# A change to a kernel

A Trainium2 kernel in raw Bass for eight cores. Each change is traced through the code before it is run; then its result is given, and at the end why.

## The inputs

From the reference program:

~~~python
kernel_name = 'mk_sandwich_d1_jaxref_1024_6cc695'
def setup_inputs(seed: int = 0):
    np.random.seed(seed)
    _w = jnp.asarray
    def _L0_attn_setup():
        import jax, jax.numpy as jnp
        import numpy as np
        D_MODEL = 1024
        N_HEADS = 16
        D_HEAD = D_MODEL // N_HEADS
        EPS = 1e-06
        def _phi(x):
            return jax.nn.elu(x) + 1.0
        key = jax.random.key(seed)
        k1, k2, k3 = jax.random.split(key, 3)
        x = jax.random.normal(k1, (4, 4096, D_MODEL), dtype=jnp.float32)
        s = 1.0 / np.sqrt(D_MODEL)
        w_qkv = jax.random.uniform(k2, (3 * D_MODEL, D_MODEL), minval=-s, maxval=s, dtype=jnp.float32)
        w_out = jax.random.uniform(k3, (D_MODEL, D_MODEL), minval=-s, maxval=s, dtype=jnp.float32)
        return {'x': x, 'w_qkv': w_qkv, 'w_out': w_out}
    _L0_attn_in = _L0_attn_setup()
    def _L0_ffn_setup():
        import math
        import jax, jax.numpy as jnp
        import numpy as np
        B, T, D = (4, 4096, 1024)
        H = 16
        HD = D // H
        CAP = int(4096 * 0.125)
        DFF = int(D * 4 * 2 / 3)
        EPS = 1e-06
        def rmsnorm(x, g):
            return x * jax.lax.rsqrt(jnp.mean(x * x, axis=-1, keepdims=True) + EPS) * g
        key = jax.random.key(seed)
        ks = jax.random.split(key, 9)
        s = lambda k, shape: jax.random.normal(k, shape, jnp.float32) * 0.02
        return {'x': jax.random.normal(ks[0], (B, T, D), jnp.float32), 'w_router': s(ks[1], (D,)), 'W_qkv': s(ks[2], (3 * D, D)), 'W_out': s(ks[3], (D, D)), 'g1': jnp.ones((D,), jnp.float32), 'g2': jnp.ones((D,), jnp.float32), 'W1': s(ks[4], (DFF, D)), 'W2': s(ks[5], (DFF, D)), 'W3': s(ks[6], (D, DFF))}
    _L0_ffn_in = _L0_ffn_setup()
    _d = {
        "L0_attn_x": _L0_attn_in["x"],
        "L0_attn_w_qkv": _L0_attn_in["w_qkv"],
        "L0_attn_w_out": _L0_attn_in["w_out"],
        "L0_ffn_w_router": _L0_ffn_in["w_router"],
        "L0_ffn_W_qkv": _L0_ffn_in["W_qkv"],
        "L0_ffn_W_out": _L0_ffn_in["W_out"],
        "L0_ffn_g1": _L0_ffn_in["g1"],
        "L0_ffn_g2": _L0_ffn_in["g2"],
        "L0_ffn_W1": _L0_ffn_in["W1"],
        "L0_ffn_W2": _L0_ffn_in["W2"],
        "L0_ffn_W3": _L0_ffn_in["W3"],
    }
    _x0 = _d["L0_attn_x"]
    _d["L0_attn_x"] = jax.random.normal(jax.random.fold_in(jax.random.key(seed), 1), (16, 2048, 1024), dtype=_x0.dtype)
    del _x0
    return _d
~~~

## The kernel

This version passes the check below. Parts that the changes do not touch are left out, as marked.

~~~python
import contextlib
import numpy as np
import ml_dtypes
import concourse.bass as bass
import concourse.mybir as mybir
from concourse.bass_utils import run_bass_kernel_spmd
from concourse.bass_core_rust import IndirectOffsetOnAxis
F32 = mybir.dt.float32
BF16 = mybir.dt.bfloat16
U32 = mybir.dt.uint32
F16 = mybir.dt.float16
ALU = mybir.AluOpType
ACT = mybir.ActivationFunctionType
AX = mybir.AxisListType
D = 1024
L = 2048
T = 16
DFF = 2730
NFFC = 22
NB = 2
NTI = NB * T
EPS_LN = 1e-5
EPS_RMS = 1e-6
EPS_DEN = 1e-6
NBLK = NTI // 4
ROUNDS = ((0, 1, 2), (3, 4, 5), (6, 7))
LAG_J, LAG_W, LAG_Z, LAG_Y = 4, 5, 6, 7
NPER = NTI + LAG_Y
SW = 5
M_X, R_3, G_A, S_W = 0, 2, 3, 4
FIRST_PICK, LAST_PICK = 24, 27
KOFF = (0, 512, 896, 1152)
MAXROUNDS = ((0, 1), (2,), (3,))
EXPROUNDS = ((0,), (1,), (2, 3))
N_W12 = 2 * NFFC
W12_SLOTS = 18
JUNK = 1024
NXB = 4
XR = 3
FIRST_QKV = [(kind, 0, p) for p in range(8) for kind in ("fq", "fk")] + [("fv", 0, g) for g in range(8)]
def dense_of(u):
    blk, t = divmod(u, 4)
# ... lines 43 to 49 stand in the diff
        return order + [("v", blk, t, 0), ("v", blk, t, 1)]
    return [FIRST_QKV[i] for i in ((0,), (1,), (2,), (3,), (4, 5), (6, 7), ())[u - NTI]]
def x_of(u):
    if u < 6:
        return ((), (4, 5), (6, 7), (), (), (8, 9))[u]
    return (u + 4,) if u + 4 < NTI else ()
def first_of(u):
    return {30: (0, 1), 31: (2, 3)}.get(u, ())
def ring_order():
    order = [("xt", n) for n in range(4)]
    for u in range(NPER):
        g = dense_of(u)
        j, w = u - LAG_J, u - LAG_W
        order += g[0:1]
        if 0 <= w < NTI:
            order.append(("ot", w))
        order += g[1:2]
        if 0 <= w < NTI:
            order.append(("wo", w, 0))
        order += g[2:4]
        if 0 <= w < NTI:
            order.append(("wo", w, 1))
        order += [("xt", n) for n in x_of(u)]
        for t in first_of(u):
            order.append(("h1", 0, t))
        order += g[4:5]
        if 0 <= j + 1 < NTI:
            order.append(("kt", j + 1))
        order += g[5:6]
    return order
def phi_no(key):
    kind, blk, p = key
    return 16 * blk + 2 * p + (kind == "k")
def v_no(key):
    return 8 * key[1] + 2 * key[2] + key[3]
def ffn_order():
    order = [(0, 0), (1, 0), (2, 0)]
    for c in range(NFFC):
        order.append((c, 1))
        if c + 3 < NFFC:
            order.append((c + 3, 0))
    return order
def beside_max(p):
# ... lines 93 to 97 left out
def select_ring():
    order = FIRST_QKV[8:] + [("nt", 0)] + [("h1", 1, t) for t in range(4)]
    for p in range(1, 8):
        order += second_qk(p)[0:2]
        if p >= 2:
            order.append(("fo", 0, p - 2))
        order += second_qk(p)[2:3]
    order += [("fv", 1, 0), ("fo", 0, 6), ("fv", 1, 1), ("fo", 0, 7)]
    for p in range(2, 8):
        order += [("fv", 1, p), ("op", 0, p - 2)]
    order += [("op", 0, 6), ("op", 0, 7), ("nt", 1)]
    for p in range(8):
        if p < 4:
            order.append(("h2", 0, p))
        if p >= 2:
            order.append(("fo", 1, p - 2))
    order += [("fo", 1, 6), ("fo", 1, 7), ("op", 1, 0), ("op", 1, 1)]
    for t in range(1, 4):
        order += [("op", 1, 2 * t), ("op", 1, 2 * t + 1), ("h2", 1, t - 1)]
    return order + [("h2", 1, 3)]
def score_order():
    order = []
    for kind, b in (("mx", 0), ("ex", 0), ("mx", 1), ("ex", 1)):
        order += [(kind, b, p, r) for p in range(8) for r in range(3)]
    return order
def build_program():
# ... lines 124 to 129 left out
    fwq_in = nc.dram_tensor("fwq", [8, 128, 1024], F32, kind="ExternalInput")
    fwk_in = nc.dram_tensor("fwk", [8, 128, 1024], F32, kind="ExternalInput")
# ... lines 132 to 135 left out
    wr_in = nc.dram_tensor("wr_in", [128, D], F32, kind="ExternalInput")
    g12_in = nc.dram_tensor("g12_in", [128, 16], F32, kind="ExternalInput")
    c_identb = nc.dram_tensor("c_identb", [128, 128], BF16, kind="ExternalInput")
    c_triu = nc.dram_tensor("c_triu", [128, 128], BF16, kind="ExternalInput")
    c_low = nc.dram_tensor("c_low", [128, 128], BF16, kind="ExternalInput")
    c_negq = nc.dram_tensor("c_negq", [128, 128], BF16, kind="ExternalInput")
    c_negk = nc.dram_tensor("c_negk", [128, 128], BF16, kind="ExternalInput")
    c_tiles = nc.dram_tensor("c_tiles", [128, 16], F32, kind="ExternalInput")
    c_iota = nc.dram_tensor("c_iota", [128, 512], F16, kind="ExternalInput")
    c_idpc = nc.dram_tensor("c_idpc", [128, 32], BF16, kind="ExternalInput")
    c_pick = nc.dram_tensor("c_pick", [128, 1024], BF16, kind="ExternalInput")
    c_identf = nc.dram_tensor("c_identf", [128, 128], F32, kind="ExternalInput")
    out = nc.dram_tensor("out", [NB, L, D], F32, kind="ExternalOutput")
    kept_scr = [nc.dram_tensor(f"kept_scr{b}", [128, T * SW], F32) for b in range(NB)]
    with contextlib.ExitStack() as ctx:
# ... lines 151 to 158 left out
        identf = sbt("identf", [128, 128], F32)
        triu = sbt("triu", [128, 128], BF16)
        low = sbt("low", [128, 128], BF16)
# ... lines 162 to 165 left out
        tiles = sbt("tiles", [128, T], F32)
        iota = sbt("iota", [128, 512], F16)
# ... lines 168 to 170 left out
        nsumw = sbt("nsumw", [128, 1], F32)
# ... lines 172 to 225 left out
        wq = wts_tensor("wq", [128, 8, 8, 128], BF16)
        wk = wts_tensor("wk", [128, 8, 8, 128], BF16)
# ... lines 228 to 239 left out
        wrbc = tkt("wrbc", [128, 1024], F32)
# ... lines 241 to 257 left out
        ld_ident, ld_const, ld_late, ld_pick = sem("ld_ident"), sem("ld_const"), sem("ld_late"), sem("ld_pick")
# ... lines 259 to 295 left out
        po = pa_ctx.enter_context(nc.psum_tensor("po", [128, 512], F32))
# ... lines 297 to 301 left out
        pv = ps_ctx.enter_context(nc.psum_tensor("pv", [128, 2, 512], F32))
# ... lines 303 to 354 left out
            if kind == "nt":
                return a_nt, b + 1
            if kind == "fo":
                return a_fo, 8 * b + key[2] + 1
            if kind == "op":
                return v_op, 8 * b + key[2] + 1
            return v_h2, 4 * b + key[2] + 1
        SLOTS = score_order()
        SLOT_NO = {key: n for n, key in enumerate(SLOTS)}
        def slot_of(key):
            return sc[SLOT_NO[key] % 2]
        def slot_read(key):
            kind, b, p, rnd = key
            if kind == "mx":
                return v_max, 24 * b + 3 * p + rnd + 1
            return a_pt, 24 * b + 3 * p + rnd + 1
        FFN = ffn_order()
        FFN_NO = {key: n for n, key in enumerate(FFN)}
        h1f = xT[:].bitcast(F32)
        def xp_rows(m):
            return h1f[:, 0, 4 * (m % 2):4 * (m % 2) + 4, :].rearrange("a k e -> a (k e)")
        def fin_rows(m):
            return h1f[:, 1, 4 * (m % 2):4 * (m % 2) + 4, :].rearrange("a k e -> a (k e)")
        def ff_slot(n):
            return ff[(n + 1) % 4]
        def sync_program(e):
            def load_x(n):
                if n >= NXB:
                    e.wait_ge(v_xln, n - NXB + 1)
                e.dma_start(out=x_sb[:, n % NXB, :],
                            in_=x_in[n // T, (n % T) * 128:(n % T + 1) * 128, :]).then_inc(ld_x[n % NXB], 16)
            def load_residual(z):
                if z >= XR:
                    e.wait_ge(st_out[z % XR], 16 * slot_uses(z - XR, XR))
                e.dma_start(out=xr[:, z % XR, :],
                            in_=x_in[z // T, (z % T) * 128:(z % T + 1) * 128, :]).then_inc(ld_xr[z % XR], 16)
            def store_default(z):
                e.wait_ge(g_y, z + 1)
                e.dma_start(out=out[z // T, (z % T) * 128:(z % T + 1) * 128, :],
                            in_=xr[:, z % XR, :]).then_inc(st_out[z % XR], 16)
            def store_kept(b):
                e.wait_ge(g_ga, T * (b + 1))
                e.dma_start(out=kept_scr[b][:, :], in_=kept[:, T * b:T * b + T, :].rearrange("a c i -> a (c i)")
# ... lines 398 to 411 stand in the diff
                e.dma_start(out=dst[:], in_=src[:, :]).then_inc(ld_late, 16)
            for u in range(NPER):
                n, z, y = u + 4, u - LAG_Z, u - LAG_Y
                if 8 <= n + 3 < NTI:
                    load_x(n + 3)
                if 0 <= y < NTI:
                    store_default(y)
                if 0 <= z + 1 < NTI:
                    load_residual(z + 1)
                if u == T + LAG_Y:
                    store_kept(0)
                if u == 33:
                    e.wait_ge(v_phi, 16 * NBLK)
                    e.dma_start(out=pick[:], in_=c_pick.rearrange("a (p k) -> a p k", p=8)).then_inc(ld_pick, 16)
            store_kept(1)
            default_stored(e, 1)
            for i in range(2):
                e.wait_ge(st_sel[i], 16 * 4)
        def gpsimd_program(e):
            for p in range(8):
                if p in (1, 2):
                    e.wait_ge(ld_x[2 * p - 1], 16)
                e.dma_start(out=wq[:, p, :, :], in_=awq[p].rearrange("a (k e) -> a k e", k=8)
                            ).then_inc(ld_wq[p], 16)
                e.dma_start(out=wk[:, p, :, :], in_=awk[p].rearrange("a (k e) -> a k e", k=8)
                            ).then_inc(ld_wk[p], 16)
            for k in range(8):
                e.dma_start(out=wv[:, k, :], in_=awv[k]).then_inc(ld_wv, 16)
            for k in range(8):
                e.dma_start(out=wo[:, k, :], in_=awo[k]).then_inc(ld_wo, 16)
            def clamp(key):
                m = phi_no(key)
                e.wait_ge(a_exp, m + 1)
                e.tensor_scalar(ee[:, m % 3, :], ee[:, m % 3, :], 1.0, 0.0, ALU.min, ALU.max).then_inc(g_min, 1)
            def residual_mean(z):
                e.wait_ge(a_rs2, z + 1)
                e.tensor_scalar(mu[:, z:z + 1], mv2[:, z, 0:1], rs2[:, z:z + 1], kept[:, z, M_X:M_X + 1],
                                ALU.mult, ALU.add).then_inc(g_mu, 1)
            def second_var(z):
                r3 = kept[:, z, R_3:R_3 + 1]
                e.wait_ge(a_rs3, z + 1)
                e.tensor_scalar(kept[:, z, S_W:S_W + 1], ssq[:, z % 4:z % 4 + 1], r3, r3,
                                ALU.mult, ALU.mult).then_inc(g_ssw, 1)
            def score(z):
                e.wait_ge(v_dot, z + 1)
                e.wait_ge(g_mu, z + 1)
                e.tensor_scalar(dot[:, z % 4:z % 4 + 1], mu[:, z:z + 1], nsumw[:], dot[:, z % 4:z % 4 + 1],
                                ALU.mult, ALU.add).then_inc(g_dot, 1)
            def default_gain(z):
                e.wait_ge(a_rs4, z + 1)
                e.tensor_scalar(kept[:, z, G_A:G_A + 1], kept[:, z, R_3:R_3 + 1], rs4[:, z % 4:z % 4 + 1], 1.0,
                                ALU.mult, ALU.add).then_inc(g_ga, 1)
# ... lines 464 to 471 left out
            def default_rows(z):
                e.wait_ge(g_gb, z + 1)
                e.tensor_scalar(xr[:, z % XR, :], xr[:, z % XR, :], kept[:, z, G_A:G_A + 1], ngb[:, z % 4 + 4:z % 4 + 5],
                                ALU.mult, ALU.add).then_inc(g_y, 1)
# ... lines 476 to 492 left out
            def load_fqk(kind, p):
                dst, src, landed = (wq, fwq_in, ld_wq) if kind == "q" else (wk, fwk_in, ld_wk)
                e.wait_ge(p_qk, phi_no((kind, NBLK - 1, p)) + 1)
                e.dma_start(out=dst[:, p, :, :], in_=src[p].rearrange("a (k e) -> a k e", k=8)).then_inc(landed[p], 16)
# ... lines 497 to 503 left out
            for u in range(NPER):
                z = u - LAG_Z
                now = 0 <= z < NTI
                qk = [key for key in dense_of(u) if key[0] in ("q", "k")]
                for i in range(4):
                    for key in qk[i:i + 1]:
# ... lines 510 to 521 left out
                for key in qk[4:]:
# ... lines 523 to 531 left out
                    e.wait_ge(p_v, 8 * NBLK)
                    for k in range(4 * (u - 32), 4 * (u - 32) + 4):
                        e.dma_start(out=wv[:, k, :], in_=fwv_in[k]).then_inc(ld_wv, 16)
            default_rows(NTI - 2)
            default_rows(NTI - 1)
            for t in range(4):
                gather_kept(1, t)
            for t in range(4):
                gather_row(1, t)
            e.wait_ge(p_wo, 2 * NTI)
            for k in range(8):
                e.dma_start(out=wo[:, k, :], in_=fwo_in[k]).then_inc(ld_wo, 16)
            e.wait_ge(p_fqk, 32)
            for i in range(16):
                load_w12(i)
            e.wait_ge(p_fv, 16)
            for i in range(16, W12_SLOTS):
                load_w12(i)
            e.wait_ge(p_op, 16)
            for i in range(W12_SLOTS, N_W12):
                if i - W12_SLOTS < NFFC:
                    load_w3(i - W12_SLOTS)
                load_w12(i)
            e.wait_ge(p_ffg, len(FFN))
            for n in range(8):
                e.indirect_dma_start(
                    out=xg2[:, n, :], out_offset=None, in_=out_rows,
                    in_offset=IndirectOffsetOnAxis(selid[:, n:n + 1], 0),
                    element_offset=(n // 4) * L * D).then_inc(ld_xg2[n], 16)
            for n in range(8):
                e.wait_ge(ld_xg2[n], 16)
            for n in range(8):
                e.wait_ge(v_fin, n + 1)
                e.indirect_dma_start(
                    out=out_rows, out_offset=IndirectOffsetOnAxis(selid[:, n:n + 1], 0),
                    in_=fin_rows(n), in_offset=None,
                    element_offset=(n // 4) * L * D).then_inc(st_sel[n % 2], 16)
        def tensor_program(e):
            def claim(key):
                g = RING_NO[key]
                if g >= 3:
                    s, count = ring_read(RING[g - 3])
                    e.wait_ge(s, count)
# ... lines 575 to 581 stand in the diff
                    r = e.matmul(dst[:, k * 128:(k + 1) * 128], xln[:, n % 2, k * 128:(k + 1) * 128], identb[:],
                                 start=True, stop=True, is_transpose=True)
                r.then_inc(p_xt, 1)
            def k_transpose(j):
                blk, t = divmod(j, 4)
                e.wait_ge(v_phi, 16 * (blk + 1))
                claim(("kt", j))
                dst = ring_bank16(("kt", j))
                for p in range(8):
                    r = e.matmul(dst[:, p * 128:(p + 1) * 128], kT[:, blk % 2, p, t * 128:(t + 1) * 128], identb[:],
                                 start=True, stop=True, is_transpose=True)
                r.then_inc(p_kt, 1)
            def o_transpose(w):
                e.wait_ge(v_norm, 3 * w + 3)
                claim(("ot", w))
                dst = ring_bank16(("ot", w))
                for p in range(8):
                    r = e.matmul(dst[:, p * 128:(p + 1) * 128], oo[:, p * 128:(p + 1) * 128], identb[:],
                                 start=True, stop=True, is_transpose=True)
                r.then_inc(p_ot, 1)
            def out_product(w, half):
                if w == 0 and half == 0:
                    e.wait_ge(ld_wo, 128)
                e.wait_ge(a_ot, w + 1)
                claim(("wo", w, half))
                dst = ring_bank(("wo", w, half))
                for k in range(8):
                    r = e.matmul(dst[:], oT[:, k * 128:(k + 1) * 128],
                                 wo[:, k, half * 512:half * 512 + 512], start=(k == 0), stop=(k == 7))
                r.then_inc(p_wo, 1)
            def dense(key):
                kind, blk = key[0], key[1]
                if kind in ("fq", "fk"):
                    project(kind, blk, key[2])
                    return
                if kind == "fv":
                    project_v(blk, key[2])
                    return
                e.wait_ge(a_xt, 4 * blk + 4)
                claim(key)
                dst = ring_bank(key)
                if kind == "v":
                    t, half = key[2], key[3]
# ... lines 625 to 638 left out
            def scores(j, rnd):
# ... lines 640 to 643 left out
                if rnd == 0 and j > LAG_Y - LAG_J:
                    e.wait_ge(v_row, j - (LAG_Y - LAG_J))
# ... lines 646 to 648 left out
                                     kT[64 * s:64 * s + 64, blk % 2, p, t * 128:(t + 1) * 128],
                                     qT[64 * s:64 * s + 64, blk % 2, p, t * 128:(t + 1) * 128],
                                     start=True, stop=True)
                r.then_inc(p_at, 1)
            def attend(j, rnd):
                blk, t = divmod(j, 4)
                first = j % T == 0
                pairs = ROUNDS[rnd]
                e.wait_ge(v_mask, 3 * j + rnd + 1)
                e.wait_ge(a_v, 8 * blk + 2 * t + 2)
                if 3 * j + rnd:
                    e.wait_ge(v_norm, 3 * j + rnd)
                if rnd == 0:
                    if j:
                        e.wait_ge(a_S, 4 * j)
                    else:
                        e.wait_ge(v_init, 1)
                    e.wait_ge(a_kk, j + 1)
                slot = 4 * (blk % 2) + t
                if j == T + LAG_Y - LAG_J and rnd == 2:
                    rank_columns(0, po[:, 400:400 + T])
                if FIRST_PICK <= j + LAG_J <= LAST_PICK and rnd != 1:
                    c = 4 * (j + LAG_J - FIRST_PICK) + rnd
                    pick_tokens(0, c, 2, po[:, 400:408], True)
                for i, p in enumerate(pairs):
                    if not first:
                        e.matmul(po[:, 130 * i:130 * i + 130], qT[:, blk % 2, p, t * 128:(t + 1) * 128],
                                 S_sb[:, p, :], start=(i == 0), stop=False)
                    for s in range(2):
                        r = e.matmul(po[:, 130 * i + 65 * s:130 * i + 65 * s + 65], at_sb[:, s, p, :],
                                     vv[:, slot, 2 * p + s, :], start=(first and i == 0 and s == 0),
                                     stop=(i == len(pairs) - 1 and s == 1))
                r.then_inc(p_o, 1)
                for p in pairs:
                    c0 = 65 * (p % 4)
                    for s in range(2):
                        r = e.matmul(pS[p // 4][64 * s:64 * s + 64, c0:c0 + 65],
                                     kk[:, p * 128 + 64 * s:p * 128 + 64 * s + 64],
                                     vv[:, slot, 2 * p + s, :], start=(first and p % 4 == 0),
                                     stop=(p % 4 == 3), skip_group_check=True)
                if rnd == 2:
                    r.then_inc(p_kv, 1)
            def score_row(y):
# ... lines 692 to 698 stand in the diff
                if y == NTI - 1:
                    e.wait_ge(a_S, 4 * NTI)
                e.matmul(row_of(y), bass.AP(s_pm, y, [[NTI, 128], [0, 128]]), identf[:],
                         start=True, stop=True, is_transpose=True).then_inc(p_row, 1)
            def pick_tokens(b, c0, n, dst, alone):
                for c in range(c0, c0 + n):
                    e.wait_ge(v_hot, T * b + c + 1)
                    for t in range(4):
                        r = e.matmul(dst[:, 2 * t:2 * t + 2], oh[:, c % 2, t * 128:(t + 1) * 128], idpc[:, c, :],
                                     start=(t == 0 and (c == c0 if alone else c == 0)),
                                     stop=(t == 3 and (c == c0 + n - 1 if alone else c == T - 1)),
                                     skip_group_check=True)
                    r.then_inc(p_sel, 1)
            def rank_columns(b, dst):
                e.wait_ge(v_hsum, (T - 1) * (b + 1))
                for c in range(T - 1):
                    r = e.matmul(dst[:, c:c + 1], hsum[:, 128 * c:128 * c + 128], onesb[:], start=True, stop=True)
                r.then_inc(p_col, 1)
            def f_claim(key):
                if key in RING_NO:
                    claim(key)
                    return
                g = FRING_NO[key]
                if g >= 2:
                    s, count = f_read(FRING[g - 2])
                    e.wait_ge(s, count)
                else:
                    for last in RING[-3:]:
                        s, count = ring_read(last)
                        e.wait_ge(s, count)
            def slot_claim(key):
                n = SLOT_NO[key]
                if n >= 2:
                    s, count = slot_read(SLOTS[n - 2])
                    e.wait_ge(s, count)
                else:
                    for last in RING[-3:]:
                        s, count = ring_read(last)
                        e.wait_ge(s, count)
                    e.wait_ge(v_mask, 3 * NTI)
                    e.wait_ge(v_row, NTI - 1)
                    e.wait_ge(v_norm, 3 * NTI)
# ... lines 741 to 891 left out
            for u in range(NPER):
                j, w, y = u - LAG_J, u - LAG_W, u - LAG_Y
# ... lines 894 to 920 left out
                for i in x_of(u):
# ... lines 922 to 1014 left out
        def vector_program(e):
            def x_stats(n):
                e.wait_ge(ld_x[n % NXB], 16 * slot_uses(n, NXB))
                if n:
                    e.wait_ge(v_mv1, n)
                for c in range(2):
                    e.bn_stats(bn6[:, 0, 6 * c:6 * c + 6], x_sb[:, n % NXB, 512 * c:512 * c + 512])
                e.drain()
                e.bn_aggr(kept[:, n, M_X:M_X + 2], bn6[:, 0, :]).then_inc(v_mv1, 1)
            def x_normal(n):
                e.wait_ge(a_rs1, n + 1)
                if n >= 2:
                    e.wait_ge(p_xt, n - 1)
                e.tensor_scalar(xln[:, n % 2, :], x_sb[:, n % NXB, :], kept[:, n, M_X:M_X + 1], rs1[:, n:n + 1],
                                ALU.subtract, ALU.mult).then_inc(v_xln, 1)
            def phi(key):
# ... lines 1031 to 1038 left out
                e.scalar_tensor_tensor(dst[:, blk % 2, p, :], ring_bank(key)[:], 0.0, ee[:, m % 3, :],
                                       ALU.max, ALU.add).then_inc(v_phi, 1)
            def mask(j, rnd):
# ... lines 1042 to 1044 left out
                e.tensor_tensor(at_sb[:, :, pairs[0]:pairs[0] + np_, :],
                                pat[:, :, 0:128 * np_].rearrange("a s (i e) -> a s i e", e=128),
                                bass.AP(triu, 0, [[128, 128], [0, 2], [0, np_], [1, 128]]),
                                ALU.mult).then_inc(v_mask, 1)
            def normal(j, rnd):
                pairs = ROUNDS[rnd]
                nh = 2 * len(pairs)
                src = po[:, 0:65 * nh].rearrange("a (h e) -> a h e", e=65)
                e.wait_ge(p_o, 3 * j + rnd + 1)
                e.tensor_scalar_max(den[:, 0:nh], src[:, :, 64:65], float(EPS_DEN))
                e.drain()
                e.reciprocal(den[:, 0:nh], den[:, 0:nh])
                e.drain()
                if rnd == 0 and j:
                    e.wait_ge(p_ot, j)
                e.tensor_tensor(oo[:, 128 * pairs[0]:128 * pairs[0] + 64 * nh].rearrange(
                                    "a (h e) -> a h e", e=64),
                                src[:, :, 0:64], bass.AP(den, 0, [[6, 128], [1, nh], [0, 64]]),
                                ALU.mult).then_inc(v_norm, 1)
            def ao_stats(w):
# ... lines 1065 to 1069 left out
                e.drain()
                e.bn_aggr(mv2[:, w, :], bn6[:, 1, :]).then_inc(v_mv2, 1)
            def residual(z):
# ... lines 1073 to 1075 left out
                e.scalar_tensor_tensor(row, ao[:], rs2[:, z:z + 1], row, ALU.mult, ALU.add).then_inc(v_x1, 1)
            def score_product(z):
                e.wait_ge(v_x1, z + 1)
                e.scalar_tensor_tensor(unread(junk_v, D), xr[:, z % XR, :], 1.0, wrbc[:], ALU.mult, ALU.mult,
# ... lines 1080 to 1084 left out
            def count_earlier(y):
# ... lines 1086 to 1089 left out
                if b and t == 1:
                    e.wait_ge(p_col, 1)
                    e.memset(hsum[:], 0.0)
                    e.drain()
                e.scalar_tensor_tensor(hsum[:, 0:128 * t], sbc[:, 0:128 * t], s_pm[:, y:y + 1], hsum[:, 0:128 * t],
                                       ALU.is_lt, ALU.add, accum_out=beat[:, b, t + 1:t + 2]).then_inc(v_hsum, 1)
            def count_own(y):
# ... lines 1097 to 1100 left out
                e.scalar_tensor_tensor(junk_v[:, 512:640], row, s_col, low[:], ALU.is_equal, ALU.mult)
                e.drain()
                e.scalar_tensor_tensor(unread(junk_v, 128), row, s_col, junk_v[:, 512:640], ALU.is_gt, ALU.add,
                                       accum_out=own[:, b, t:t + 1])
                e.drain()
            def ranks(b, columns):
                e.tensor_tensor(place[:, b, :], own[:, b, :], tiles[:], ALU.add)
                e.tensor_tensor(behind[:], beat[:, b, 1:T + 1], beat[:, b, 0:T], ALU.subtract)
                e.drain()
                e.tensor_tensor(place[:, b, :], place[:, b, :], behind[:], ALU.subtract)
                e.drain()
                e.wait_ge(p_col, b + 1)
                e.tensor_tensor(place[:, b, 0:T - 1], columns[:, 0:T - 1], place[:, b, 0:T - 1], ALU.add
                                ).then_inc(v_rank, 1)
                e.drain()
            def one_hot(b, tiles):
                for c in tiles:
                    if T * b + c >= 2:
                        e.wait_ge(p_sel, T * b + c - 1)
                    e.tensor_scalar(oh[:, c % 2, :], iota[:], place[:, b, c:c + 1], None, ALU.is_equal
                                    ).then_inc(v_hot, 1)
            def add_picked(c):
# ... lines 1123 to 1125 left out
                else:
                    e.wait_ge(v_pick, (c - 1) // 2)
                    e.tensor_tensor(selc[:, 0, :], po[:, 400:408], selc[:, 0, :], ALU.add).then_inc(v_pick, 1)
            def select(b):
# ... lines 1130 to 1132 left out
                e.drain()
                for i in range(2):
                    e.scalar_tensor_tensor(selv[:, i, :], selc[:, b, 1 - i:8:2], (128.0, 16.0)[i], selc[:, b, i:8:2],
                                           ALU.mult, ALU.add)
                e.drain()
                e.tensor_copy(keptid[:, 4 * b:4 * b + 4], selv[:, 1, :])
                e.tensor_copy(selid[:, 4 * b:4 * b + 4], selv[:, 0, :]).then_inc(v_selid, 1)
            def undo_gains(b):
# ... lines 1141 to 1144 left out
                e.drain()
                e.tensor_tensor(k1[:, n:n + 4], k2[:, n:n + 4], back[:, n:n + 4, R_3], ALU.mult)
                e.tensor_tensor(k3[:, n:n + 4], k2[:, n:n + 4], back[:, n:n + 4, M_X], ALU.mult)
                e.drain()
# ... lines 1149 to 1172 left out
            def row_max(b, p, rnd):
                src = slot_of(("mx", b, p, rnd))
                e.wait_ge(p_max, 24 * b + 3 * p + rnd + 1)
                c0 = 0
                for qc in MAXROUNDS[rnd]:
                    width = 128 * (qc + 1)
                    r = e.tensor_reduce(nmx[:, b, qc, :, p], src[:, :, c0:c0 + width], AX.X, ALU.max, negate=True)
                    c0 += width
                r.then_inc(v_max, 1)
            def split_max(b):
                e.drain()
                e.tensor_copy(hl[:, b, :, :, 0:8], nmx[:, b, :, :, :])
                e.drain()
                e.tensor_tensor(hl[:, b, :, :, 8:16], nmx[:, b, :, :, :], hl[:, b, :, :, 0:8],
                                ALU.subtract).then_inc(v_hl, 1)
            def f_normal(b, p):
                n = 8 * b + p
                src = pv[:, :, 0:260].rearrange("a s (q e) -> a s q e", e=65)
# ... lines 1191 to 1193 left out
                e.reciprocal(dn[:].rearrange("a (s q e) -> a s q e", s=2, e=1), src[:, :, :, 64:65])
                e.drain()
                if n >= 2:
                    e.wait_ge(p_fo, n - 1)
                e.tensor_tensor(of[:, p % 2, :, :].rearrange("a q (s e) -> a s q e", s=2), src[:, :, :, 0:64],
                                bass.AP(dn, 0, [[8, 128], [4, 2], [1, 4], [0, 64]]), ALU.mult).then_inc(v_fnorm, 1)
            def add_residual(b, g):
# ... lines 1201 to 1203 left out
                e.tensor_tensor(dst, f_bank(("op", b, g))[:], dst, ALU.add).then_inc(v_op, 1)
# ... lines 1205 to 1214 left out
                e.tensor_tensor(act[:, b, c, :], ff_slot(n)[:, 1, :], sil[:, n % 4, :], ALU.mult).then_inc(v_act, 1)
            def last_rows(m):
                b, t = divmod(m, 4)
                src = ff_slot(len(FFN) + m)
                e.wait_ge(p_w3, m + 1)
                if m >= 2:
                    e.wait_ge(v_fin, m - 1)
                for half in range(2):
                    r = e.tensor_tensor(xp_rows(m)[:, half * 512:half * 512 + 512], src[:, half, :],
                                        xs[:, b, t, half * 512:half * 512 + 512], ALU.add)
                r.then_inc(v_xp, 1)
                e.drain()
                for half in range(2):
                    e.bn_stats(bnp[:, 6 * half:6 * half + 6], xp_rows(m)[:, half * 512:half * 512 + 512])
                e.drain()
                e.bn_aggr(mvp[:, m, :], bnp[:]).then_inc(v_mvp, 1)
                e.wait_ge(a_rrp, m + 1)
                e.tensor_tensor(offp[:, m:m + 1], mvp[:, m, 0:1], rrp[:, m:m + 1], ALU.mult)
                if m >= 2:
                    e.wait_ge(st_sel[m % 2], 16 * slot_uses(m - 2, 2))
                e.wait_ge(v_x1g, m + 1)
                e.scalar_tensor_tensor(fin_rows(m), xp_rows(m), rrp[:, m:m + 1], xg2[:, m, :],
                                       ALU.mult, ALU.add)
                e.drain()
                e.tensor_scalar(fin_rows(m), fin_rows(m), offp[:, m:m + 1], None,
                                ALU.subtract).then_inc(v_fin, 1)
            def residual_again(m):
                e.wait_ge(ld_xg2[m], 16)
                e.tensor_scalar(xg2[:, m, :], xg2[:, m, :], k2[:, m:m + 1], k3[:, m:m + 1],
                                ALU.mult, ALU.add).then_inc(v_x1g, 1)
            e.memset(vv[:, :, :, 64:65], 1.0)
            e.memset(S_sb[:], 0.0)
            e.memset(hsum[:], 0.0)
            e.memset(beat[:], 0.0)
            e.memset(onesb[:], 1.0).then_inc(v_init, 1)
            x_stats(0)
            for n in range(4):
                if n < 3:
                    x_stats(n + 1)
                x_normal(n)
            for u in range(NPER):
                j, w, z, y = u - LAG_J, u - LAG_W, u - LAG_Z, u - LAG_Y
# ... lines 1257 to 1266 stand in the diff
                    residual(z)
                for key in g[0:1]:
                    phi(key)
                if now:
                    normal(j, 0)
                if FIRST_PICK <= u <= LAST_PICK:
                    add_picked(4 * (u - FIRST_PICK) + 1)
                if now:
                    mask(j, 1)
                if FIRST_PICK <= u <= LAST_PICK:
# ... lines 1277 to 1283 stand in the diff
                    first_norm(0, 0)
                    first_norm(0, 1)
                if 0 <= z < NTI:
                    score_product(z)
                for key in g[2:3]:
                    phi(key)
                if now:
                    normal(j, 1)
# ... lines 1292 to 1299 stand in the diff
                    normal(j, 2)
                if FIRST_PICK <= u <= LAST_PICK:
                    add_picked(4 * (u - FIRST_PICK) + 3)
                if u == LAST_PICK:
                    select(0)
                if y == T:
                    ranks(0, po[:, 400:400 + T])
                for key in g[4:6]:
# ... lines 1308 to 1314 stand in the diff
                    first_norm(0, 3)
                if 0 <= y < NTI - 1:
                    count_earlier(y)
                    count_own(y)
                if FIRST_PICK <= u + 1 <= LAST_PICK:
                    one_hot(0, range(4 * (u + 1 - FIRST_PICK), 4 * (u + 1 - FIRST_PICK) + 2))
            count_earlier(NTI - 1)
            row_copy(NTI - 1)
            count_own(NTI - 1)
            ranks(1, pS[0][:, 0:T])
            one_hot(1, range(T))
            select(1)
            residual_norm(0, 0)
            residual_norm(0, 1)
            for p in range(8):
                for r in range(3):
                    row_max(0, p, r)
                if p < 2:
                    residual_norm(0, p + 2)
                if p == 4:
                    e.memset(hl[:], 0.0)
            split_max(0)
            undo_gains(1)
            first_norm(1, 0)
            first_norm(1, 1)
            for t in range(4):
                gain("h1", 1, t, p_h1, v_h1)
                if t < 2:
                    first_norm(1, t + 2)
            for p in range(7):
                f_normal(0, p)
                if p < 4:
                    residual_norm(1, p)
            for p in range(8):
                row_max(1, p, 0)
                row_max(1, p, 1)
                if p == 0:
                    f_normal(0, 7)
                if p >= 2:
                    add_residual(0, p - 2)
                row_max(1, p, 2)
            add_residual(0, 6)
            add_residual(0, 7)
# ... lines 1358 to 1385 left out
        def scalar_program(e):
            def inv_sqrt(dst, src, tmp, scale, eps, s):
                e.activation(tmp, src, ACT.Ln, bias=float(eps), scale=scale)
                e.drain()
                e.activation(dst, tmp, ACT.Exp, scale=-0.5).then_inc(s, 1)
            def x_rstd(n):
                e.wait_ge(v_mv1, n + 1)
                inv_sqrt(rs1[:, n:n + 1], kept[:, n, M_X + 1:M_X + 2], lnv[:, 0, n % 2:n % 2 + 1], 1.0, EPS_LN, a_rs1)
# ... lines 1394 to 1445 left out
            def x1_square(z):
# ... lines 1447 to 1450 left out
                e.drain()
# ... lines 1452 to 1457 left out
                for t in range(4):
                    e.wait_ge(ld_back[t], 16 * (b + 1))
                inv_sqrt(rr1[:, n:n + 4], back[:, n:n + 4, S_W], rl[:, n:n + 4], 1.0 / D, EPS_RMS, a_rr1)
            def qk_copy(kind, b, p):
                n = 16 * b + 2 * p + (kind == "fk")
                e.wait_ge(p_fqk, n + 1)
                e.wait_ge(p_kv, NTI if b else NTI - 4)
                e.copy((qT if kind == "fq" else kT)[:, b, p, :], f_bank((kind, b, p))[:]).then_inc(a_fqk, 1)
            def fv_copy(b, g):
                t, half = divmod(g, 2)
                e.wait_ge(p_fv, 8 * b + g + 1)
                e.wait_ge(p_kv, NTI if b else NTI - 4)
                e.copy(vv[:, 4 * b + t, 8 * half:8 * half + 8, 0:64],
                       f_bank(("fv", b, g))[:].rearrange("a (h e) -> a h e", e=64)).then_inc(a_fv, 1)
            def max_copy(b):
                e.wait_ge(p_nt, b + 1)
                e.copy(nmT[:, b, :], f_bank16(("nt", b))[:, 0:512]).then_inc(a_nt, 1)
            def soft_exp(b, p, rnd):
                n = 8 * b + p
                width = 512 if rnd == 0 else 384
                o = KOFF[rnd]
                e.wait_ge(p_sc, 3 * n + rnd + 1)
                if n >= 2:
                    e.wait_ge(p_pv, n - 1)
                e.activation(PT[:, p % 2, :, o:o + width], slot_of(("ex", b, p, rnd))[:, :, 0:width], ACT.Exp,
                             scale=0.125).then_inc(a_pt, 1)
            def of_copy(b, p):
                e.wait_ge(p_fo, 8 * b + p + 1)
                e.copy(xT[:, b, p, :], f_bank16(("fo", b, p))[:, 0:512]).then_inc(a_fo, 1)
            def second_rms(b, t):
                n = 4 * b + t
                e.wait_ge(v_op, 8 * b + 2 * t + 2)
                e.activation(unread(junk_s, D), xs[:, b, t, :], ACT.Square,
                             accum_out=sq2[:, n:n + 1])
                e.drain()
                inv_sqrt(rr2[:, n:n + 1], sq2[:, n:n + 1], rl2[:, n:n + 1], 1.0 / D, EPS_RMS, a_rr2)
            def silu(n):
                e.wait_ge(p_ffa, n + 1)
                if n >= 4:
                    e.wait_ge(v_act, n - 3)
                e.activation(sil[:, n % 4, :], ff_slot(n)[:, 0, :], ACT.Silu).then_inc(a_sil, 1)
            def last_rstd(m):
# ... lines 1500 to 1515 stand in the diff
                for key in g[0:1]:
                    evacuate(key)
                if 0 <= w < NTI:
                    o_copy(w)
                for key in g[1:2]:
                    evacuate(key)
                if 0 <= z < NTI:
                    x1_square(z)
                if 0 <= w < NTI:
                    ao_copy(w, 0)
                for key in g[2:3]:
                    evacuate(key)
                for key in g[3:4]:
                    evacuate(key)
                if 0 <= z < NTI:
# ... lines 1531 to 1537 stand in the diff
                for key in g[4:5]:
                    evacuate(key)
                if 0 <= j + 1 < NTI:
                    k_copy(j + 1)
                for key in g[5:6]:
                    evacuate(key)
            for key in FIRST_QKV[8:22]:
                evacuate(key)
            first_rstd(1)
            for key in FIRST_QKV[22:24]:
                evacuate(key)
            max_copy(0)
            for p in range(8):
                g = second_qk(p)
                soft_exp(0, p, 0)
                for key in g[0:1]:
                    qk_copy(*key)
                soft_exp(0, p, 1)
                for key in g[1:2]:
                    qk_copy(*key)
                soft_exp(0, p, 2)
                if p >= 2:
                    of_copy(0, p - 2)
                for key in g[2:3]:
                    qk_copy(*key)
            default_stored(e, 1)
            for p in range(8):
                fv_copy(1, p)
                if p < 2:
                    of_copy(0, p + 6)
                if p in (5, 7):
                    second_rms(0, (p - 5) // 2)
            second_rms(0, 2)
            max_copy(1)
            for p in range(8):
                soft_exp(1, p, 0)
                if p == 0:
                    second_rms(0, 3)
                soft_exp(1, p, 1)
                soft_exp(1, p, 2)
                if p >= 2:
                    of_copy(1, p - 2)
            of_copy(1, 6)
# ... lines 1581 to 1609 left out
def kernel(L0_attn_x, L0_attn_w_qkv, L0_attn_w_out, L0_ffn_w_router,
# ... lines 1611 to 1620 left out
    consts = dict(
        c_identb=np.eye(128, dtype=np.float32).astype(ml_dtypes.bfloat16),
        c_triu=(rows[:, None] <= rows[None, :]).astype(ml_dtypes.bfloat16),
        c_low=later.T.astype(ml_dtypes.bfloat16),
# ... lines 1625 to 1627 left out
        c_identf=np.eye(128, dtype=np.float32),
        c_tiles=np.tile(128 * np.arange(16, dtype=np.float32)[None, :], (128, 1)),
        c_iota=np.tile(np.arange(512, dtype=np.float16)[None, :], (128, 1)),
# ... lines 1631 to 1646 left out
    weights = dict(
# ... lines 1648 to 1657 left out
        wr_in=np.ascontiguousarray(np.tile(wr[None, :], (128, 1))),
# ... lines 1659 to 1671 left out
~~~

## The check

Each version is built for the chip and then run in the instruction-level simulator with its race detector on. The run must end, and the outputs must be finite and agree with the reference within bounds. A version can fail by a data race, a semaphore race, a deadlock, NaN or inf, wrong values, a read of memory that it has not written, or a refusal by the build. The simulator fills memory that was never written with NaN and refuses most reads of bytes that still belong to an earlier tile.

## Change 1, to the kernel above

~~~diff
--- before.py
+++ after.py
@@ -43,7 +43,7 @@
     if blk < 2:
         qk = [[(kind, b, p) for p in range(8) for kind in "qk"] for b in range(2)]
         v = [[("v", b, tt, half) for tt in range(4) for half in range(2)] for b in range(2)]
-        order = qk[0] + qk[1][0:6] + v[0] + qk[1][6:16] + v[1]
+        order = qk[0] + qk[1][0:6] + v[0] + qk[1][6:10] + v[1][0:2] + qk[1][10:14] + v[1][2:4] + qk[1][14:16] + v[1][4:8]
         return order[6 * u:6 * u + 6]
     if blk < NBLK:
         order = [(kind, blk, p) for p in (2 * t, 2 * t + 1) for kind in "qk"]
@@ -398,14 +398,14 @@
                             ).then_inc(st_kept[b], 16)
             load_x(0)
             e.dma_start(out=identb[:], in_=c_identb[:, :]).then_inc(ld_ident, 16)
+            e.dma_start(out=triu[:], in_=c_triu[:, :]).then_inc(ld_ident, 16)
             for n in range(1, 4):
                 load_x(n)
             for n in range(4, 8):
                 e.wait_ge(ld_wk[(1, 2, 4, 5)[n - 4]], 16)
                 load_x(n)
             e.wait_ge(ld_wv, 128)
-            for dst, src in ((triu, c_triu), (wrbc, wr_in), (identf, c_identf), (low, c_low), (tiles, c_tiles),
-                             (iota, c_iota)):
+            for dst, src in ((wrbc, wr_in), (identf, c_identf), (low, c_low), (tiles, c_tiles), (iota, c_iota)):
                 e.dma_start(out=dst[:], in_=src[:, :]).then_inc(ld_const, 16)
             e.dma_start(out=idpc[:], in_=c_idpc.rearrange("a (c i) -> a c i", i=2)).then_inc(ld_const, 16)
             for dst, src in ((negq, c_negq), (negk, c_negk), (g12, g12_in)):
@@ -575,7 +575,7 @@
             def x_transpose(n):
                 e.wait_ge(v_xln, n + 1)
                 if n == 0:
-                    e.wait_ge(ld_ident, 16)
+                    e.wait_ge(ld_ident, 32)
                 claim(("xt", n))
                 dst = ring_bank16(("xt", n))
                 for k in range(8):
@@ -692,7 +692,7 @@
                 j = y + LAG_Y - LAG_J
                 e.wait_ge(g_score, y + 1)
                 if y == 0:
-                    e.wait_ge(ld_const, 16 * 7)
+                    e.wait_ge(ld_const, 16 * 6)
                 else:
                     e.wait_ge(v_row, y)
                 e.wait_ge(v_mask, min(3 * j + 2, 3 * NTI))
@@ -1257,10 +1257,7 @@
                 g = dense_of(u)
                 now = 0 <= j < NTI
                 if u == LAG_J:
-                    e.wait_ge(ld_const, 16 * 7)
-                if u == LAG_W:
-                    e.tensor_reduce(nsumw[:], wrbc[:], AX.X, ALU.add, negate=True)
-                    e.drain()
+                    e.wait_ge(ld_ident, 32)
                 if now:
                     mask(j, 0)
                 if 0 <= z < NTI:
@@ -1277,7 +1274,7 @@
                     one_hot(0, range(4 * (u - FIRST_PICK) + 2, 4 * (u - FIRST_PICK) + 4))
                 for key in g[1:2]:
                     phi(key)
-                for n in x_of(u):
+                for n in x_of(u)[0:1]:
                     x_normal(n)
                 if u == 30:
                     undo_gains(0)
@@ -1292,8 +1289,12 @@
                     mask(j, 2)
                 if 0 <= y < NTI - 1:
                     row_copy(y)
+                for n in x_of(u + 1)[0:1]:
+                    x_stats(n)
                 for key in g[3:4]:
                     phi(key)
+                for n in x_of(u)[1:2]:
+                    x_normal(n)
                 for t in first_of(u):
                     gain("h1", 0, t, p_h1, v_h1)
                 if now:
@@ -1308,7 +1309,11 @@
                     phi(key)
                 if 0 <= w < NTI:
                     ao_stats(w)
-                for n in x_of(u + 1):
+                if u == LAG_W:
+                    e.wait_ge(ld_const, 16 * 6)
+                    e.tensor_reduce(nsumw[:], wrbc[:], AX.X, ALU.add, negate=True)
+                    e.drain()
+                for n in x_of(u + 1)[1:2]:
                     x_stats(n)
                 if u == 30:
                     first_norm(0, 2)
@@ -1500,16 +1505,18 @@
                 e.wait_ge(v_mvp, m + 1)
                 inv_sqrt(rrp[:, m:m + 1], mvp[:, m, 1:2], rlp[:, m:m + 1], 1.0, EPS_LN, a_rrp)
             e.wait_ge(v_init, 1)
+            x_rstd(0)
             for n in range(4):
-                x_rstd(n)
+                if n < 3:
+                    x_rstd(n + 1)
                 x_spread(n)
             for u in range(NPER):
-                j, w, z = u - LAG_J, u - LAG_W, u - LAG_Z
+                n, j, w, z = u + 4, u - LAG_J, u - LAG_W, u - LAG_Z
                 g = dense_of(u)
                 now = 0 <= j < NTI
                 if 0 <= z < NTI:
                     ao_rstd(z)
-                for n in x_of(u):
+                if n < NTI:
                     x_rstd(n)
                 if u == 29:
                     first_rstd(0)
@@ -1531,7 +1538,7 @@
                     second_rstd(z)
                 if 0 <= w < NTI:
                     ao_copy(w, 1)
-                for n in x_of(u):
+                if n < NTI:
                     x_spread(n)
                 if now:
                     state_copy(j)
~~~

### Trace

**Step 1. The hunks.**
- `dense_of`, blk < 2: the second block's last ten q/k keys and eight v keys are interleaved. This touches ring positions and the orders of phi, v and clamp.
- sync: the `triu` load moves up and counts on `ld_ident`; the `ld_const` group shrinks by one.
- tensor `x_transpose(0)`: `ld_ident` 16 becomes 32.
- tensor `score_row(0)`: `ld_const` 112 becomes 96.
- vector, loop head: the wait becomes `ld_ident` 32; the `nsumw` reduction leaves this place.
- vector, middle: `x_normal` takes `x_of(u)[0:1]` early and `[1:2]` after `phi(g[3])`; `x_stats(x_of(u+1)[0])` goes before `phi(g[3])`.
- vector, end: the `nsumw` reduction comes after `ao_stats`, behind `ld_const` 96; `x_stats` takes `[1:2]`.
- scalar prologue: `x_rstd(n+1)` goes before `x_spread(n)`.
- scalar loop: `x_rstd` and `x_spread` take `n = u + 4` in place of `x_of(u)`.

**Step 2. The dense order.** The list length is 16 + 6 + 8 + 4 + 2 + 4 + 2 + 2 + 4 = 48, which is eight trips of six.
- u=2 holds indices 12..17, four keys of block 0 and two of block 1.
- u=5 holds `qk[1][6:10]` and `v[1][0:2]`.
- u=6 holds `qk[1][10:14]` and `v[1][2:4]`.
- u=7 holds `qk[1][14:16]` and `v[1][4:8]`.

Within each kind the order stays ascending, so `phi_no` and `v_no` still match the counts. Block 1 is first attended at j=4, u=8, after all of these. `ring_order` calls the same function, so ring numbering follows. Nothing is lost or doubled.

**Step 3. Constants.** `ld_ident` now receives two DMAs, 32 in total. Both waiters ask for the full 32. The Trainium skill's DMA page says an intermediate value shared by two DMAs in flight proves nothing; only the full total is used here, so that hazard does not arise. `ld_const` receives five loads plus `idpc`: 6 × 16 = 96, and both waiters ask for 96. `triu` is first read by `mask(0, 0)` at u=4, behind `e.wait_ge(ld_ident, 32)`.

**Step 4. `nsumw`.** It is written at u=5 on the vector engine, after the wait for 96. Its reader is gpsimd `score(z)`, which waits `v_dot >= z + 1`. `score_product(0)` comes at u=7 on the same vector queue, after the reduction and its drain. `wrbc` is read by `score_product` only from u=7. `low`, `tiles` and `iota` are read at u=7 or later, also behind the wait at u=5. This move is ordered.

**Step 5. Prologues.** The vector runs x_stats(0), x_stats(1), x_normal(0), x_stats(2), x_normal(1), x_stats(3), x_normal(2), x_normal(3). The scalar runs x_rstd(0), x_rstd(1), x_spread(0), and so on. `x_rstd(1)` waits `v_mv1 >= 2`, which the vector meets before `x_normal(0)`; `x_normal(0)` needs only `a_rs1 >= 1`. `x_rstd(2)` needs `v_mv1 >= 3`, met by x_stats(2), which comes after x_normal(0), whose input is ready. The prologue ends with `v_mv1` = 4 and `a_rs1` = 4. There is no cycle in it.

**Step 6. Which x tiles each engine handles in the first trips.** `x_of` is (), (4, 5), (6, 7), (), (), (8, 9) for u=0..5, and (u+4,) after that.

Vector `x_stats`:
- u=0: tile 4 before phi(g[3]), tile 5 at the end.
- u=1: tile 6, then tile 7 at the end.
- u=4: tiles 8 and 9.
- u=5: tile 10.

Scalar, new: tile 4 at u=0, 5 at u=1, 6 at u=2, 7 at u=3, 8 at u=4, 9 at u=5, 10 at u=6. Each tile is still covered exactly once. The tensor program and the ring still use `x_of(u)`, so the scalar is now on a different schedule from the vector, the tensor engine and the ring. Does that schedule still make progress?

**Step 7. Trip u=0 on the scalar engine.** `z` is -7, so there is no `ao_rstd`. Then `if n < NTI: x_rstd(n)` runs with n=4: `e.wait_ge(v_mv1, n + 1)` asks for 5. This stands before `for key in g[0:1]: evacuate(key)`. So no dense key is evacuated until `x_stats(4)` has finished.

**Step 8. Trip u=0 on the vector engine.** `v_mv1` is 4 on entry. `j` is -4, so mask and normal are skipped. Then `phi(g[0])` runs with g[0] = ("q", 0, 0), m = 0. It reads `ee[:, 0, :]`. Next are `phi(g[1])` and `phi(g[2])`, and only then `x_stats(4)`, whose `bn_aggr` makes `v_mv1` 5.

Who fills `ee[:, 0, :]`? gpsimd `clamp` rewrites it behind `e.wait_ge(a_exp, m + 1)`, that is `a_exp >= 1`. `a_exp` counts the exponentials, which belong to the scalar's `evacuate`; that body and the waits of `phi` (the lines before its `scalar_tensor_tensor`) are left out. The value needed is max(x, 0) plus the clamped exponential, so a correct `phi` must wait for the clamp (`g_min`), and the passing code had to order these.

The ring of waits is then:
- scalar `x_rstd(4)` waits for vector `x_stats(4)`;
- vector `x_stats(4)` stands behind `phi(("q", 0, 0))` on an in-order queue;
- that `phi` waits for gpsimd `clamp`;
- `clamp` waits for `a_exp >= 1`;
- the scalar's first exponential stands behind `x_rstd(4)`.

Can anything else raise `v_mv1`? Its only printed increment is in `x_stats`, run by the vector alone. In the earlier text `x_of(0)` was empty, so the scalar went straight to the evacuation. The cycle closes on every schedule.

**Step 9. Would the spread block too?** At u=0 the scalar's `x_spread(4)` comes before evacuation of g[4] and g[5]. The ring places ("xt", 4) in trip 1, after trip 0's six keys and four of trip 1's. With `claim` looking back three banks, ("xt", 4) needs trip 1's keys evacuated, and the scalar would do that only after the spread. This is a second cycle, independent of the first, though it is met later.

**Step 10. Remaining vector moves.** At u=1 the order is x_normal(4), x_stats(6), x_normal(5), x_stats(7). `load_x(6)` needs `v_xln >= 3` and `load_x(7)` needs 4, both from the prologue. `x_normal(5)` waits `p_xt >= 4`, already reached by the prologue tiles. `x_normal(5)` also needs `a_rs1 >= 6`, and the scalar at u=1 runs `x_rstd(5)` at its head. `x_normal(7)` at u=2 would need `a_rs1 >= 8`, but the scalar runs `x_rstd(7)` only at u=3, while trip 2's later evacuations and phis interlock with it: one more sign of the mismatch.

**Step 11. Weighing.** The constants, the dense order and the `nsumw` move all close. The scalar's one-tile-per-trip schedule does not: at u=0 it waits for `v_mv1 >= 5` while the vector, with `v_mv1` at 4, should sit in the first `phi`, which depends on the scalar's first evacuation. The only unseen link is the wait inside `phi`; without it there would be a race in the passing code. The forecast is a deadlock in the first main trip, before any output is stored.

Verdict before the run: it deadlocks (chance of passing: 2 in 100).

### Result

The version deadlocked.

~~~text
DeadlockException: Deadlock detected!
simulate(): machine quiescent with 5 timeline(s) still parked — deadlock:
  Core 0: DVE waits for PL, PL waits for ACT, ACT waits for DVE.
  Core 0: DVE is stuck at I-9884 (EventSemaphore, just before kernel.py:1039): g_min (Sem179) is 0 and must be >= 1. PL I-14886 (TensorScalarPtr, kernel.py:445) would add 1, but comes 1 instruction after I-14885, where PL is stuck; 127 more instructions would add to it.
  Core 0: PL is stuck at I-14885 (EventSemaphore, just before kernel.py:445): a_exp (Sem178) is 0 and must be >= 1. ACT I-12627 (Activation, kernel.py:1426) would add 1, but comes 5 instructions after I-12622, where ACT is stuck; 127 more instructions would add to it.
  Core 0: ACT is stuck at I-12622 (EventSemaphore, just before kernel.py:1393): v_mv1 (Sem172) is 4 and must be >= 5. DVE I-9895 (BNStatsAggregate, kernel.py:1023) would add 1, but comes 11 instructions after I-9884, where DVE is stuck; 27 more instructions would add to it.
  Core 0: SP is stuck at I-74 (EventSemaphore, just before kernel.py:384): v_xln (Sem174) is 4 and must be >= 5. DVE I-9914 (TensorScalarPtr, kernel.py:1028) would add 1, but comes 30 instructions after I-9884, where DVE is stuck; 27 more instructions would add to it.
  Core 0: PE is stuck at I-332 (EventSemaphore, just before kernel.py:637): v_phi (Sem180) is 0 and must be >= 1. DVE I-9885 (TensorScalarPtr, kernel.py:1039) would add 1, but comes 1 instruction after I-9884, where DVE is stuck; 127 more instructions would add to it.
~~~

## Trying a fix

Step 8 found this cycle: DVE needs g_min 1, PL needs a_exp 1, and ACT's x_rstd(4) holds v_mv1 at 4 of 5; SP and PE follow. Restoring x_of(u) for x_rstd also calls for it in x_spread, whose separate cycle Step 9 found.

~~~diff
--- before.py
+++ after.py
@@ -1512,10 +1512,10 @@
                 x_spread(n)
             for u in range(NPER):
-                n, j, w, z = u + 4, u - LAG_J, u - LAG_W, u - LAG_Z
+                j, w, z = u - LAG_J, u - LAG_W, u - LAG_Z
                 g = dense_of(u)
                 now = 0 <= j < NTI
                 if 0 <= z < NTI:
                     ao_rstd(z)
-                if n < NTI:
+                for n in x_of(u):
                     x_rstd(n)
                 if u == 29:
@@ -1539,5 +1539,5 @@
                 if 0 <= w < NTI:
                     ao_copy(w, 1)
-                if n < NTI:
+                for n in x_of(u):
                     x_spread(n)
                 if now:
~~~

Trip 0 again evacuates before any further x_rstd. In trip 1, x_rstd(4) and x_rstd(5) need v_mv1 of 6, reached at the end of vector trip 0. Tile 5 is normalised after phi(g[3]), before the spread needs it. Tiles 6 and 7 are spread before block 1's first key in trip 2. The prologue, constants, split vector work and dense order stay changed. The remaining risk is a left-out wait that depends on the old dense order or constant count. Chance of passing: 88 in 100.

The patched version passed the check.

The run confirms that the whole patch passes; it was not run on a chip. It cures the fault by removing the backward wait, without adding order. It gives up the scalar loop's one-tile-per-trip schedule and keeps the prologue, constants, dense order and vector moves. The `x_spread` hunk was not tested alone, so the second cycle stays unproven. Other places to mend, such as a later `x_rstd` in the trip, were not tried.

## Why change 1 failed

The deciding rule comes from the code and the message: a wait holds everything behind it on its engine, so a cycle of such waits never ends. Before the change, the empty `x_of(0)` protected these lines: the scalar had no tile to ask for in that trip and went straight to the evacuation.

A chip would hang too, since it has the same semaphore waits in per-engine instruction streams (not run).

The trace in hindsight. The forecast of a deadlock was right, by the real cause; steps 7 and 8 decided it.

Step 11 is false in "The only unseen link is the wait inside `phi`": the `a_exp` increment, inside `evacuate`, is also in left-out lines, as step 8 itself said. The message settles both links.

Steps 4 and 7 miscount `z`, since `LAG_Z` is 6: at u=0 `z` is -6, not -7, and `score_product(0)`, with its read of `wrbc`, comes at u=6, not u=7. Both conclusions survive: `ao_rstd` is still skipped at u=0, and the `nsumw` reduction at u=5 still comes first.

Step 9's second cycle rests on a left-out wait in `x_spread`; step 10's mismatch at `x_normal(7)` recounts correctly. No run reached either. The patched version has neither, since the scalar follows `x_of(u)` again. The order, constant and `nsumw` moves of steps 2 to 4 stand in it.

To carry over. When one engine's loop changes which tile it handles per trip, write out the first trips of every engine that shares the semaphores, and check that each wait's increment does not stand behind work that the waiting engine has yet to do.
